# A change to a kernel

A Trainium2 kernel in raw Bass. Each change is traced through the code before it is run; then its result is given, and at the end why.

## The inputs

From the reference program:

~~~python
kernel_name = 'mk_adaln_attn_ffn_d1_seqx_r4_553b1d'
~~~

The reference program's inputs, by name, type and shape:

~~~text
x: float32 [8, 512, 256]
cond_1024: float32 [8, 256]
L0_cond_Wx: float32 [256, 256]
L0_cond_Wh: float32 [256, 256]
L0_cond_b: float32 [256]
L0_attn_A_log: float32 [64]
L0_attn_D: float32 [256]
L0_attn_C_re: float32 [256, 64]
L0_attn_C_im: float32 [256, 64]
L0_attn_log_dt: float32 [256]
L0_cond2_W_f: float32 [256, 256]
L0_cond2_b_f: float32 [256]
L0_cond2_W_i: float32 [256, 256]
L0_cond2_b_i: float32 [256]
L0_cond2_W_h: float32 [256, 256]
L0_cond2_b_h: float32 [256]
L0_ffn_router_w: float32 [256, 16]
L0_ffn_router_b: float32 [16]
L0_ffn_w_gate: float32 [16, 256, 352]
L0_ffn_w_up: float32 [16, 256, 352]
L0_ffn_w_down: float32 [16, 352, 256]
L0_ffn_sw_gate: float32 [256, 352]
L0_ffn_sw_up: float32 [256, 352]
L0_ffn_sw_down: float32 [352, 256]
~~~

## The kernel

This version passes the check below. Parts that the changes do not touch are left out, as marked.

~~~python
from contextlib import ExitStack
import concourse.bass as bass
from concourse import mybir
F32 = mybir.dt.float32
I32 = mybir.dt.int32
BF16 = mybir.dt.bfloat16
F32R = mybir.dt.float32r
ACT = mybir.ActivationFunctionType
ALU = mybir.AluOpType
AX = mybir.AxisListType
P = 128
B, S, D = 8, 512, 256
C = D // P
TB = S // P
R = B * TB
Q = 32
J = P // Q
W = D // J
FILL = 256
G = 8
NST = 64
NH = NST // Q
NG = D // J
CG = 4
NCH = NG // CG
F = 352
FT = [(0, 128), (128, 128), (256, 96)]
NE, K = 16, 2
# ... lines 29 to 31 left out
DX = D + 1
# ... lines 33 to 40 left out
TURNS = [[(0, t, 6, t) for t in range(4)], [(1, t, 7, t) for t in range(4)], [(c, 4, 6, c) for c in range(2)]]
EARLY = 2
def build(nc, x_tok, x_steps, h0_rec, h0_gate, wx_d, wh_d, b_rec_d, a_bc_d, a_q_d, dt_bc_d, dt_q_d, c_q_d, d_k_d,
# ... lines 44 to 48 left out
    with ExitStack() as ctx:
        def sb(name, shape, dt=F32):
            return ctx.enter_context(nc.sbuf_tensor(name, shape, dt))
        def sem(name):
            return ctx.enter_context(nc.semaphore(name))
        xtok = sb("xtok", [P, R, D])
        wx = sb("wx", [P, C, D])
        wh = sb("wh", [P, C, D])
        brow = sb("brow", [1, D])
        h0r = sb("h0r", [P, C, B])
# ... lines 59 to 64 left out
        d_k = sb("d_k", [P, NCH])
# ... lines 66 to 69 left out
        rw = sb("rw", [P, C, NE])
        rb = sb("rb", [P, NE])
        ident = sb("ident", [P, P])
        consts = sb("consts", [P, 8])
        iota_t = sb("iota_t", [P, P])
        tri = sb("tri", [P, 2, P])
# ... lines 76 to 81 left out
        xst = sb("xst", [P, 2, C, G, B])
        zt = sb("zt", [P, 2, W])
        hring = sb("hring", [P, 2 * G, C, B])
        shared = ExitStack()
        big = shared.enter_context(nc.sbuf_tensor("big", [P, R * D], F32))
        uT = big[:, :].rearrange("p (k t b) -> p k t b", k=C, b=B)
        hidT = big[:, :].rearrange("p (c r t) -> p c r t", c=C, t=P)
        tok = shared.enter_context(nc.sbuf_tensor("tok", [P, R * DX], F32))
        u_tok = tok[:, 0:R * D].rearrange("p (g j r) -> p g j r", j=J, r=R)
        hid_tok = tok[:, :].rearrange("p (r d) -> p r d", d=DX)
        mid = shared.enter_context(nc.sbuf_tensor("mid", [P, R * D], F32))
# ... lines 93 to 107 left out
        qx = part(6144, [2, CG * NH, P])
# ... lines 109 to 111 left out
        ysb = part(10240, [2, CG, P])
        ctmp = part(11264, [CG * NH, B])
        cblk = part(11328, [CG, NH, J])
        ksb = part(11392, [P])
        gbuf = part(0, [2, 8, 512])
        rt = part(0, [14, R * NE])
        sm = part(7168, [16, R])
        idx = arena[:, 7680:7680 + 4 * R].bitcast(I32).rearrange("p (k r) -> p k r", k=4)
        wt = part(7808, [2, R])
        lgT = part(8000, [2, 512])
        swg = part(9100, [C, F])
# ... lines 123 to 130 stand in the diff
        yo = arena[:, 0:2560].rearrange("p (z t d) -> p z t d", z=2, t=CT)
        ew = arena[:, 2560:2560 + 2 * EW].rearrange("p (z w) -> p z w", z=2)
        back = (big[:, :].rearrange("p (r d) -> p r d", d=D), tok[:, 0:R * D].rearrange("p (r d) -> p r d", d=D))
        shared.close()
        def place(name, shape, dt=F32R):
            return ctx.enter_context(nc.sbuf_tensor(name, shape, dt))
# ... lines 137 to 149 left out
        gate_of = lambda w: w[:, 0:C * F].rearrange("p (c f) -> p c f", c=C)
        up_of = lambda w: w[:, C * F:2 * C * F].rearrange("p (c f) -> p c f", c=C)
# ... lines 152 to 164 stand in the diff
        s_xs = [sem("s_xs0"), sem("s_xs1")]
        s_kst = sem("s_kst")
# ... lines 167 to 173 left out
        loads = ((wx, wx_d), (brow, b_rec_d), (tri, tri_d), (wh, wh_d), (h0r, h0_rec), (a_q, a_q_d), (dt_q, dt_q_d), (a_bc, a_bc_d),
                 (dt_bc, dt_bc_d), (c_q, c_q_d), (d_k, d_k_d), (consts, consts_d), (iota_t, iota_t_d))
# ... lines 176 to 181 stand in the diff
                sp.dma_start(xst[:, z], x_steps[z]).then_inc(s_xs[z], 16)
            for dst, src in loads:
# ... lines 184 to 187 left out
            kv = k_pad[:, P:2 * P].rearrange("(c q j) t -> j c q t", c=J, j=CG)
            def ahead(i, z):
                sp.wait_ge(s_xdone, 2 * i + z + 1)
                sp.dma_start(xst[:, z], x_steps[bass.ds(2 * i + 2 + z, 1)].rearrange("o p k t b -> (o p) k t b")).then_inc(s_xs[z], 16)
            with sp.Fori(0, NCH) as i:
                for z in range(2):
                    ahead(i, z)
                sp.wait_ge(s_kev, i + 1)
                for j in range(CG):
                    sp.dma_start(kv[j, :, bass.ds(i, 1)].rearrange("c q t -> (c q) t"), ksb[Q * j:Q * j + J]).then_inc(s_kst, 16)
                sp.dma_start(results[bass.ds(i * (K * N // NCH), K * N // NCH)].rearrange("(p t d) c -> p t (d c)", p=P, d=2), zero[:].unsqueeze(1).to_broadcast([P, K * N // NCH // P // 2, 2 * D])).then_inc(s_yz, 16)
            with sp.Fori(NCH, NCH + PIECES) as i:
                for z in range(2):
                    ahead(i, z)
                sp.dma_start(xtok[:, bass.ds(i * (R // PIECES) - NCH * (R // PIECES), R // PIECES)], x_tok[:, bass.ds(i * (R // PIECES) - NCH * (R // PIECES), R // PIECES)]).then_inc(s_x, 16)
# ... lines 203 to 207 left out
            sp.wait_ge(s_kst, 16 + 16 * CG * NCH)
            kt = bass.AP(k_pad.tensor, 1, [[1, P], [2 * P * NG, J], [2 * P, NG], [1, P]])
            def toeplitz(z, chunk):
                for g in range(CG):
                    sp.dma_start(tp[:, z, g, :, 0:P], kt[:, :, bass.ds(chunk * CG + g, 1), :].rearrange("p j o t -> p j (o t)")).then_inc(s_t0[z], 16)
# ... lines 213 to 216 left out
            with sp.Fori(1, NCH // 2) as i:
                for z in range(2):
                    sp.wait_ge(s_tmm, 2 * i + z - 1)
                    toeplitz(z, 2 * i + z)
            if stage == 1:
                sp.wait_ge(s_x1, NCH)
                sp.dma_start(out, xtok[:]).then_inc(s_out, 16)
                sp.wait_ge(s_out, 16)
                return
            if stage == 2:
                sp.wait_ge(s_hid, 2 * B)
                sp.dma_start(out.rearrange("p r d -> p (r d)"), big[:]).then_inc(s_out, 16)
                sp.wait_ge(s_out, 16)
                return
            sp.wait_ge(s_x1, NCH)
            sp.dma_start(swg, sh_gate).then_inc(s_sw, 16)
            sp.dma_start(swu, sh_up).then_inc(s_sw, 16)
            sp.dma_start(swd, sh_down).then_inc(s_sw, 16)
            def weights(z, e):
                sp.dma_start(gate_of(ew[:, z]), ex_gate[bass.ds(e, 1)].rearrange("o p c f -> (o p) c f")).then_inc(s_ew[z], 16)
                sp.dma_start(up_of(ew[:, z]), ex_up[bass.ds(e, 1)].rearrange("o p c f -> (o p) c f")).then_inc(s_ew[z], 16)
                sp.dma_start(down_of(ew[:, z]), ex_down[bass.ds(e, 1)].rearrange("o p c f -> (o p) c f")).then_inc(s_ew[z], 16)
            def inputs(z, e):
                sp.dma_start(xg[:, z], slots_in[bass.ds(e * CAP, CAP)].rearrange("(t p) d -> p t d", p=P)).then_inc(s_xg[z], 16)
# ... lines 241 to 253 left out
            for z in range(2):
                sp.wait_ge(s_yst[z], 8 * CT * NE)
            sp.wait_ge(s_edn, CT * NE)
# ... lines 257 to 259 left out
            for g in range(R // BACK):
                sp.wait_ge(s_comb, K * BACK * (g + 1))
                sp.dma_start(out[:, BACK * g:BACK * g + BACK], xtok[:, BACK * g:BACK * g + BACK]).then_inc(s_out, 16)
            sp.wait_ge(s_out, 16 * (R // BACK))
        @block.gpsimd
        def _(pool):
# ... lines 266 to 268 left out
            def decay_args(z, chunk, done):
                d = dta_q[:, bass.ds(CG * chunk, CG), :].rearrange("p g h -> p (g h)")
                pool.tensor_tensor(qx[:, z], d.unsqueeze(2).to_broadcast([P, CG * NH, P]), iota_t[:].unsqueeze(1).to_broadcast([P, CG * NH, P]), ALU.mult).then_inc(done, 1)
            def power_args(z, chunk):
                pool.tensor_tensor(tp[:, z, :, :, P:P + NST].rearrange("p g j n -> p (g j) n"), dt_bc[:, bass.ds(CG * chunk, CG), :].rearrange("p g j -> p (g j)").unsqueeze(2).to_broadcast([P, CG * J, NST]),
                                   a_bc[:].unsqueeze(1).to_broadcast([P, CG * J, NST]), ALU.mult).then_inc(s_pa, 1)
# ... lines 275 to 281 left out
            pool.wait_ge(s_kmm, NCH)
# ... lines 283 to 287 left out
            def conv_args(s, z):
                pool.wait_ge(s_zero, 1)
                pool.wait_ge(s_tmm, s + 1)
                power_args(z, s + 2)
                pool.wait_ge(s_zero, 1)
                pool.wait_ge(s_qmm, 2 * s + 2)
# ... lines 294 to 299 left out
            def gate_products(n, b, z):
# ... lines 301 to 304 left out
                pool.tensor_tensor(v(4), v(0), v(2), ALU.mult).then_inc(s_ap, 1)
# ... lines 306 to 308 left out
                pool.tensor_tensor(v(5), v(1), v(2), ALU.mult).then_inc(s_ip, 1)
# ... lines 310 to 312 left out
                pool.tensor_tensor(v(5), v(5), v(3), ALU.mult).then_inc(s_new, 1)
# ... lines 314 to 317 left out
            def scaled_new(n, z):
# ... lines 319 to 321 left out
                pool.tensor_tensor(gbuf[:, z, 5], gbuf[:, z, 5], gbuf[:, z, 7], ALU.mult).then_inc(s_w, 1)
            def hidden_sum(n, b, z):
                pool.wait_ge(s_zero, 1)
                pool.wait_ge(s_cs, n + 1)
                pool.tensor_tensor(hidT[:, z, bass.ds(TB * b, TB), :].rearrange("p r t -> p (r t)"), gbuf[:, z, 7], gbuf[:, z, 6], ALU.add).then_inc(s_hid, 1)
# ... lines 327 to 331 left out
            hidden_sum(2 * B - 2, B - 1, 0)
            scaled_new(2 * B - 1, 1)
# ... lines 334 to 351 stand in the diff
            for k in range(K):
                if k >= 1:
                    pool.wait_ge(s_sc, 16 * R * k)
                pool.tensor_copy(hid_tok[:, :, D], rows_to[:, k]).then_inc(s_rows, 1)
                pool.wait_ge(s_rows, k + 1)
                for r in range(R):
                    pool.indirect_dma_start(out=slots_in[:, :], out_offset=bass.IndirectOffsetOnAxis(ap=idx[:, k, r:r + 1], axis=0),
                                            in_=hid_tok[:, r, :], in_offset=None, bounds_check=NE * CAP - 1, oob_is_err=False).then_inc(s_sc, 16)
            def weights_lo(i, z, wait):
                pool.wait_ge(s_zero, 1)
                pool.wait_ge(s_whi, 2 * i + z + 1)
                if wait:
# ... lines 364 to 379 left out
            pool.wait_ge(s_smm, 3 * B)
            pool.wait_ge(s_yz, 16 * NCH)
            weights_lo(0, 0, False)
            for e in range(NE):
                expert(e // 2, e % 2, e < 2, e + 1 < NE)
        @block.tensor
        def _(pe):
            pe.wait_ge(s_ps0, 1)
            pe.wait_ge(s_zero, 1)
            zero16 = zero[:].bitcast(BF16)
            def keep_up(columns):
                nc.tensor.matmul(ps[:, 6, 0:columns], zero16[:, 0:P], zero16[:, 0:columns], start=True, stop=True)
            def kernel_sums():
                for h in range(NH):
                    for j in range(CG):
                        last = nc.tensor.matmul(ps[Q * j:Q * j + J, 2, 0:P], cblk[:, j, h], qx[:, 0, NH * j + h], start=h == 0, stop=h == NH - 1, tile_position=(0, Q * j))
                last.then_inc(s_kmm, 1)
            def xpart(bank, t):
                for k in range(C):
                    for j in range(J):
                        nc.tensor.matmul(ps[Q * j:Q * j + B, bank, t * W:(t + 1) * W], xst[:, bank, k, t], wx[:, k, j * W:(j + 1) * W],
                                         start=t == 0 and k == 0, stop=False, skip_group_check=True, tile_position=(0, Q * j))
                for j in range(J):
                    last = nc.tensor.matmul(ps[Q * j:Q * j + B, bank, t * W:(t + 1) * W], tri[0:1, 1, 0:B], brow[:, j * W:(j + 1) * W],
                                            start=False, stop=False, skip_group_check=True, tile_position=(0, Q * j))
                return last
            for _ in range(WARM):
                keep_up(512)
            pe.wait_ge(s_const, LOADED)
            pe.wait_ge(s_xs[0], 16)
            for t in range(G):
                last = xpart(0, t)
            last.then_inc(s_xdone, 1)
# ... lines 413 to 420 stand in the diff
                    last.then_inc(s_sum, 1)
                    if more:
                        if t == 0:
                            pe.wait_ge(s_xs[1 - bank], 16 * i + 16 + 16 * bank)
                        last = xpart(1 - bank, t)
                        if t == G - 1:
                            last.then_inc(s_xdone, 1)
                    if kernel and n == 11:
                        pe.wait_ge(s_ps0, 1)
# ... lines 430 to 434 left out
            with pe.Fori(0, NCH) as i:
                for bank in range(2):
                    steps(i, bank, True, True)
            with pe.Fori(NCH, IT - 1) as i:
                for bank in range(2):
                    steps(i, bank, True, False)
            for bank in range(2):
                steps(IT - 1, bank, bank == 0, False)
            pe.wait_ge(s_hist, 2 * IT)
            pe.wait_ge(s_late, LATE)
            n = 0
            for tb in range(TB):
# ... lines 447 to 453 stand in the diff
                        n += 1
            def own_block(s, z, wait):
                pe.wait_ge(s_ust, s + 1)
                pe.wait_ge(s_pe, s + 1)
                pe.wait_ge(s_t0[z], 8 * CG * (s - z) + 16 * CG)
                for g in range(CG):
                    if wait and g % 2 == 0:
                        pe.wait_ge(s_y, 2 * s - 3 + g // 2)
                    o = (g % 2) * (P + NST)
# ... lines 463 to 467 left out
                last.then_inc(s_tmm, 1)
                keep_up(128)
            def carried(s, z):
                pe.wait_ge(s_ps0, 1)
                pe.wait_ge(s_xc, s + 1)
                pe.wait_ge(s_qe, s + 1)
                for g in range(CG):
# ... lines 475 to 479 left out
                    if g % 2 == 1:
                        last.then_inc(s_qmm, 1)
                    keep_up(128)
            def by_time(s, z, wait):
                pe.wait_ge(s_y, 2 * s + 2)
                if wait:
                    pe.wait_ge(s_x1, s - 1)
                for g in range(CG):
                    last = nc.tensor.transpose(ps[:, 4 + z, g * P:(g + 1) * P], ysb[:, z, g], ident[:])
# ... lines 489 to 495 stand in the diff
            for s in (2, 3):
                own_block(s, s % 2, True)
                carried(s - 1, 1 - s % 2)
                by_time(s - 2, s % 2, False)
            with pe.Fori(2, NCH // 2) as i:
# ... lines 501 to 509 left out
            def x1_turned(b):
                for c in range(C):
                    if b >= 4:
                        pe.wait_ge(s_hev, 2 * (b - 4) + c + 1)
# ... lines 514 to 518 left out
            def hid_turned(b):
                pe.wait_ge(s_hid, 2 * b + 2)
                for c in range(C):
                    if b + 3 < B:
                        pe.wait_ge(s_x1ev, 2 * (b + 3) + c + 1)
                    else:
                        pe.wait_ge(s_hev, 2 * (b - 1) + c + 1)
                    for tb in range(TB):
                        last = nc.tensor.transpose(ps[:, 6 + c, tb * P:(tb + 1) * P], hidT[:, c, 4 * b + tb, :], ident[:])
                    last.then_inc(s_htr, 1)
            pe.wait_ge(s_x1, NCH)
            x1_turned(0)
            for b in range(B):
# ... lines 532 to 534 left out
                for z in range(2):
                    if b >= 1:
                        pe.wait_ge(s_fic, 3 * (2 * b + z) - 3)
                    for q in range(3):
                        for c in range(C):
                            last = nc.tensor.matmul(ps[:, 3 * z + q, :], gw[:, q, c, z * P:(z + 1) * P], x1T[:, c, 4 * b:4 * b + 4, :].rearrange("p r t -> p (r t)"), start=c == 0, stop=c == C - 1)
# ... lines 541 to 585 stand in the diff
                    if u == 2:
                        pe.wait_ge(s_xev, 6 * i + 3 * z + 1)
                    for c, t, bank, at in TURNS[u]:
                        last = nc.tensor.transpose(ps[:, bank, at * P:(at + 1) * P], xg[:, z, t, c * P:(c + 1) * P], ident[:])
                    last.then_inc(s_xtr, 1)
            def expert(i, z, first, more):
                pe.wait_ge(s_xev, 6 * i + 3 * z + 3)
                pe.wait_ge(s_wlo, 2 * i + z + 1)
                for m in range(6):
                    hf, f = m // 3, m % 3
                    f0, fw = FT[f]
# ... lines 597 to 625 left out
        def _(act):
            act.preload_act_table(ACT.Tanh)
# ... lines 628 to 630 left out
            nc.scalar.activation(dt_bc[:], dt_bc[:], ACT.Exp).then_inc(s_dtm, 1)
            nc.scalar.activation(dt_q[:], dt_q[:], ACT.Exp).then_inc(s_dtm, 1)
            act.wait_ge(s_dta, 1)
# ... lines 634 to 641 stand in the diff
                        last = nc.scalar.activation(qx[:, 0, n - 2], qx[:, 0, n - 2], ACT.Exp, scale=-1.0)
                        if n == 1 + CG * NH:
                            last.then_inc(s_kqe, 1)
            with act.Fori(0, NCH) as i:
# ... lines 646 to 677 stand in the diff
            def x1_out(b):
                for c in range(C):
                    act.wait_ge(s_zero, 1)
                    act.wait_ge(s_x1tr, 2 * b + c + 1)
                    nc.scalar.activation(x1T[:, c, bass.ds(TB * b, TB), :], ps[:, 6 + c, :].rearrange("p (r t) -> p r t", r=TB), ACT.Copy).then_inc(s_x1ev, 1)
            def gates(n, z, wait):
                act.wait_ge(s_gmm, n + 1)
                if wait:
# ... lines 686 to 688 left out
            def hid_out(b):
                for c in range(C):
                    act.wait_ge(s_zero, 1)
                    act.wait_ge(s_htr, 2 * b + c + 1)
                    nc.scalar.activation(hid_tok[:, bass.ds(TB * b, TB), c * P:(c + 1) * P], ps[:, 6 + c, :].rearrange("p (r d) -> p r d", r=TB), ACT.Copy).then_inc(s_hev, 1)
# ... lines 694 to 703 left out
                    gates(2 * b + z, z, True)
                hid_out(b - 2)
# ... lines 706 to 730 stand in the diff
                for p in parts:
                    at = (gate_of, up_of, down_of)[p]
                    last = nc.scalar.activation(at(ew_hi[:, z]), at(ew[:, z]), ACT.Copy)
                if 2 in parts:
                    last.then_inc(s_whi, 1)
            def inputs_hi(i, z, units):
                for u in units:
                    act.wait_ge(s_xtr, 6 * i + 3 * z + u + 1)
                    c, t, bank, at = TURNS[u][0]
# ... lines 740 to 745 left out
            def expert(i, z, first, more):
                def product_hi(m):
                    hf, f = m // 3, m % 3
                    fw = FT[f][1]
                    act.wait_ge(s_eact, 12 * i + 6 * z + m + 1)
                    nc.scalar.activation(eact_hi[0:fw, f, hf * HALF:(hf + 1) * HALF], eprod[0:fw, m % 2], ACT.Copy).then_inc(s_ehi, 1)
                def results_out(t):
# ... lines 753 to 755 left out
                    nc.scalar.activation(yo[:, z, t], ps[:, 4 + (z + t) % 2, 0:D], ACT.Copy).then_inc(s_eev, 1)
                for m in range(6):
                    fw = FT[m % 3][1]
# ... lines 759 to 761 left out
                    nc.scalar.activation(esil[0:fw, m % 2], ps[0:fw, m % 2, 0:HALF], ACT.Silu).then_inc(s_esil, 1)
# ... lines 763 to 778 left out
            with act.Fori(1, NE // 2 - 1) as i:
                for z in range(2):
                    expert(i, z, False, True)
            for z in range(2):
                expert(NE // 2 - 1, z, False, z == 0)
        @block.vector
        def _(dve):
            chain = [0]
            def link(ins):
                ins.then_inc(s_c, 1)
                chain[0] = chain[0] + 1
                dve.wait_ge(s_c, chain[0])
# ... lines 791 to 797 stand in the diff
                c = c_q[:, bass.ds(CG * i, CG), :].rearrange("p g h -> p (g h)")
                nc.vector.tensor_tensor(cblk.rearrange("p g h j -> p (g h) j"), c.unsqueeze(2).to_broadcast([P, CG * NH, J]), consts[:, 0:J].unsqueeze(1).to_broadcast([P, CG * NH, J]), ALU.mult).then_inc(s_kc, 1)
            def kernel_out(i):
                dve.wait_ge(s_kmm, i + 1)
                dve.wait_ge(s_kst, 16 * CG * i + 16)
                nc.vector.tensor_scalar(ksb[:, 1:P], ps[:, 2, 1:P], 1.0, None, ALU.mult)
# ... lines 804 to 815 stand in the diff
                    if n == G:
                        keep(i, 0)
# ... lines 818 to 821 left out
                keep(i, 1)
            with dve.Fori(0, NCH) as i:
# ... lines 824 to 839 stand in the diff
                dve.wait_ge(s_tmm, chunk + 1)
                for hb in range(2):
                    last = nc.vector.transpose(stt[:, z].rearrange("p (hb gn) r -> p hb (gn r)", hb=2)[:, hb].rearrange("p (g n) -> p g n", g=2),
                                               ps[:, 2 * z + hb, 0:2 * (P + NST)].rearrange("p (g t) -> p g t", g=2)[:, :, P:P + NST])
                link(last)
                sv = stt[:, z].rearrange("p n (b t) -> p n b t", t=TB)
                lv = lam[:, bass.ds(CG * chunk, CG), :].rearrange("p g h -> p (g h)").unsqueeze(2).to_broadcast([P, CG * NH, B])
                for tb in range(1, TB - 1):
                    link(nc.vector.tensor_tensor(ctmp, sv[:, :, :, tb - 1], lv, ALU.mult))
                    link(nc.vector.tensor_tensor(sv[:, :, :, tb], sv[:, :, :, tb], ctmp, ALU.add))
                cv = c_q[:, bass.ds(CG * chunk, CG), :].rearrange("p g h -> p (g h)").unsqueeze(2).unsqueeze(3).to_broadcast([P, CG * NH, B, TB - 1])
                nc.vector.tensor_tensor(xc[:, z].rearrange("p n (b t) -> p n b t", t=TB)[:, :, :, 1:TB], sv[:, :, :, 0:TB - 1], cv, ALU.mult).then_inc(s_xc, 1)
            def add_x(chunk, z):
                dve.wait_ge(s_ytr, chunk + 1)
                for j in range(J):
# ... lines 855 to 861 stand in the diff
            for z in range(2):
                states(z, z)
# ... lines 864 to 867 left out
            with dve.Fori(1, NCH // 2 - 1) as i:
# ... lines 869 to 882 left out
            def sums(n, z):
                dve.wait_ge(s_w, n + 1)
                nc.vector.tensor_tensor_scan(gbuf[:, z, 7], gbuf[:, z, 5], zeros, 0.0, ALU.add, ALU.add).then_inc(s_cs, 1)
# ... lines 886 to 890 left out
            def products(n, b, z):
# ... lines 892 to 894 left out
                nc.vector.tensor_tensor_scan(v(7)[:, ::-1], v(4)[:, ::-1], zeros, 1.0, ALU.mult, ALU.add).then_inc(s_q, 1)
# ... lines 896 to 913 left out
            def shared_sum(b):
                dve.wait_ge(s_sdn, b + 1)
                dve.wait_ge(s_hadd, 2 * b + 2)
# ... lines 917 to 923 left out
            dve.wait_ge(s_ltr, 1)
# ... lines 925 to 944 left out
            nc.vector.tensor_tensor(v(9), v(4), v(5), ALU.add).then_inc(s_cnt, 1)
# ... lines 946 to 967 left out
            for b in range(1, B):
                if b >= EARLY:
                    for f, (f0, fw) in enumerate(FT):
                        nf = 3 * b + f
                        dve.wait_ge(s_ssil, nf + 1)
                        dve.wait_ge(s_sdn, b)
                        nc.vector.tensor_tensor(sact3[0:fw, f], ssil[0:fw, nf % 2], ps[0:fw, 2 + nf % 2, :], ALU.mult).then_inc(s_sact, 1)
                shared_sum(b)
            def inputs_lo(i, z):
                for u, tiles in enumerate(TURNS):
                    dve.wait_ge(s_xhi, 6 * i + 3 * z + u + 1)
                    c, t, bank, at = tiles[0]
# ... lines 980 to 986 left out
            def expert(i, z, first, more):
                def product_lo(m):
                    hf, f = m // 3, m % 3
                    fw = FT[f][1]
                    dve.wait_ge(s_ehi, 12 * i + 6 * z + m + 1)
                    at = slice(hf * HALF, (hf + 1) * HALF)
                    nc.vector.tensor_tensor(eact_lo[0:fw, f, at], eprod[0:fw, m % 2], eact_hi[0:fw, f, at].bitcast(F32), ALU.subtract).then_inc(s_elo, 1)
                for m in range(6):
                    fw = FT[m % 3][1]
# ... lines 996 to 998 left out
                    nc.vector.tensor_tensor(eprod[0:fw, m % 2], esil[0:fw, m % 2], ps[0:fw, 2 + m % 2, 0:HALF], ALU.mult).then_inc(s_eact, 1)
# ... lines 1000 to 1012 left out
            for g in range(R // BACK):
                dve.wait_ge(s_back[g], 16 * K)
                for k in range(K):
                    for r in range(BACK * g, BACK * g + BACK):
                        if k >= 1:
                            dve.wait_ge(s_comb, K * BACK * g + (k - 1) * BACK + r % BACK + 1)
                        nc.vector.scalar_tensor_tensor(xtok[:, r], back[k][:, r], wt[:, k, r:r + 1], xtok[:, r], ALU.mult, ALU.add).then_inc(s_comb, 1)
STAGE = 0
def kernel(x, cond_1024, L0_cond_Wx, L0_cond_Wh, L0_cond_b, L0_attn_A_log, L0_attn_D, L0_attn_C_re, L0_attn_C_im,
# ... lines 1022 to 1039 left out
    d_k = np.zeros((J, Q, NCH), f32)
# ... lines 1041 to 1047 left out
    tri = np.stack([np.triu(np.ones((P, P)), 1), np.ones((P, P))], 1).astype(f32)
# ... lines 1049 to 1089 left out
~~~

## The check

Each version is built for the chip and then run in the instruction-level simulator with its race detector on. The run must end, and the outputs must be finite and agree with the reference within bounds. A version can fail by a data race, a semaphore race, a deadlock, NaN or inf, wrong values, a read of memory that it has not written, or a refusal by the build. The simulator fills memory that was never written with NaN and refuses most reads of bytes that still belong to an earlier tile.

## Change 1, to the kernel above

~~~diff
--- before.py
+++ after.py
@@ -123,8 +123,9 @@
         swu = part(9804, [C, F])
         swd = part(10508, [3, D])
         sact3 = mid[:, 6416:7952].rearrange("p (f t) -> p f t", f=3)
-        sup = mid[:, 3840:4864].rearrange("p (z t) -> p z t", z=2)
         ssil = part(8000, [2, 512])
+        early_sil = mid[:, 0:1536].rearrange("p (z t) -> p z t", z=3)
+        early_up = mid[:, 2576:4112].rearrange("p (z t) -> p z t", z=3)
         xg = mid[:, 0:XG].rearrange("p (z t d) -> p z t d", z=2, t=CT)
         esil = mid[:, 5136:5776].rearrange("p (z t) -> p z t", z=2)
         eprod = mid[:, 5776:6416].rearrange("p (z t) -> p z t", z=2)
@@ -152,13 +153,13 @@
         down_of = lambda w: w[:, 2 * C * F:EW].rearrange("p (f d) -> p f d", f=3)
         ps = ctx.enter_context(nc.psum_tensor("ps", [P, 8, 512], F32))
         names = """s_const s_x s_ps0 s_zero s_dtm s_dta s_lam s_kq s_kqe s_kc s_kmm s_kev s_sum s_zt s_h s_xdone s_hist
-            s_utr s_uev s_ust s_pa s_pe s_qa s_qe s_tmm s_st s_xc s_qmm s_y s_ytr s_x1 s_c s_out
+            s_utr s_uev s_uea s_ust s_pa s_pe s_qa s_qe s_tmm s_st s_xc s_qmm s_y s_ytr s_x1 s_c s_out
             s_x1tr s_x1ev s_gmm s_fic s_r s_ap s_ip s_new s_q s_w s_cs s_hid s_htr s_hev s_hadd s_lg s_lge s_ltr s_z s_e s_cnt s_rank s_idx
             s_sw s_smm s_ssil s_sact s_sdn s_sacc s_sc s_zf
             s_yz s_rows s_dest s_xtr s_xhi s_xev s_whi s_wlo s_emm s_esil s_eact s_ehi s_elo s_edn s_eev s_comb""".split()
         sems = {n: sem(n) for n in names}
         (s_const, s_x, s_ps0, s_zero, s_dtm, s_dta, s_lam, s_kq, s_kqe, s_kc, s_kmm, s_kev, s_sum, s_zt, s_h, s_xdone, s_hist,
-         s_utr, s_uev, s_ust, s_pa, s_pe, s_qa, s_qe, s_tmm, s_st, s_xc, s_qmm, s_y, s_ytr, s_x1, s_c, s_out,
+         s_utr, s_uev, s_uea, s_ust, s_pa, s_pe, s_qa, s_qe, s_tmm, s_st, s_xc, s_qmm, s_y, s_ytr, s_x1, s_c, s_out,
          s_x1tr, s_x1ev, s_gmm, s_fic, s_r, s_ap, s_ip, s_new, s_q, s_w, s_cs, s_hid, s_htr, s_hev, s_hadd, s_lg, s_lge, s_ltr, s_z, s_e, s_cnt, s_rank, s_idx,
          s_sw, s_smm, s_ssil, s_sact, s_sdn, s_sacc, s_sc, s_zf,
          s_yz, s_rows, s_dest, s_xtr, s_xhi, s_xev, s_whi, s_wlo, s_emm, s_esil, s_eact, s_ehi, s_elo, s_edn, s_eev, s_comb) = [sems[n] for n in names]
@@ -176,6 +177,14 @@
         late = ((ident, ident_d), (h0g, h0_gate), (gw, gate_w), (gb, gate_b), (rw, router_w), (rb, router_b),
                 (resets, resets_d), (iota_e, iota_e_d), (rows_to, rows_to_d))
         LOADED, LATE = 16 * len(loads), 16 * len(late)
+        def u_out(engine, copy, half, done):
+            for n in range(half, 2 * C * TB, 2):
+                tb, k, bq = n // (2 * C), n // 2 % C, n % 2
+                engine.wait_ge(s_utr, n + 1)
+                for j in range(J):
+                    last = copy(u_tok[:, Q * k:Q * k + Q, j, :].rearrange("p g (b t) -> p g b t", t=TB)[:, :, 4 * bq:4 * bq + 4, tb],
+                                ps[:, 2 + n % 4, :].rearrange("p (b j g) -> p j g b", b=4, j=J)[:, j])
+                last.then_inc(done, 1)
         @block.sync
         def _(sp):
             for z in range(2):
@@ -334,18 +343,23 @@
             hidden_sum(2 * B - 1, B - 1, 1)
             if stage == 2:
                 return
-            for n in range(2 * B):
-                b, c = n // 2, n % 2
-                pool.wait_ge(s_hev, n + 1)
-                pool.tensor_tensor(xtok[:, 4 * b:4 * b + 4, c * P:(c + 1) * P], xtok[:, 4 * b:4 * b + 4, c * P:(c + 1) * P],
-                                   hid_tok[:, 4 * b:4 * b + 4, c * P:(c + 1) * P], ALU.add).then_inc(s_hadd, 1)
-            for b in range(EARLY):
+            def add_hidden(b):
+                for c in range(C):
+                    pool.wait_ge(s_hev, 2 * b + c + 1)
+                    pool.tensor_tensor(xtok[:, 4 * b:4 * b + 4, c * P:(c + 1) * P], xtok[:, 4 * b:4 * b + 4, c * P:(c + 1) * P],
+                                       hid_tok[:, 4 * b:4 * b + 4, c * P:(c + 1) * P], ALU.add).then_inc(s_hadd, 1)
+            def early_products(b):
                 for f, (f0, fw) in enumerate(FT):
-                    nf = 3 * b + f
-                    pool.wait_ge(s_ssil, nf + 1)
+                    pool.wait_ge(s_ssil, 3 * b + f + 1)
                     if b >= 1:
                         pool.wait_ge(s_sdn, b)
-                    pool.tensor_tensor(sact3[0:fw, f], ssil[0:fw, nf % 2], sup[0:fw, nf % 2], ALU.mult).then_inc(s_sact, 1)
+                    pool.tensor_tensor(sact3[0:fw, f], early_sil[0:fw, f], early_up[0:fw, f], ALU.mult).then_inc(s_sact, 1)
+            early_products(0)
+            for b in range(B // 2):
+                add_hidden(b)
+            early_products(1)
+            for b in range(B // 2, B):
+                add_hidden(b)
             pool.wait_ge(s_zf, 16 * NE)
             pool.wait_ge(s_idx, 1)
             pool.wait_ge(s_late, LATE)
@@ -413,8 +427,8 @@
             def steps(i, bank, more, kernel):
                 for t in range(G):
                     n = bank * G + t
-                    pe.wait_ge(s_h, 2 * G * i + n + 1)
                     for k in range(C):
+                        pe.wait_ge(s_h, 4 * G * i + 2 * n + k + 1)
                         for j in range(J):
                             last = nc.tensor.matmul(ps[Q * j:Q * j + B, bank, t * W:(t + 1) * W], hring[:, (n - 1) % (2 * G), k], wh[:, k, j * W:(j + 1) * W],
                                                     start=False, stop=True, skip_group_check=True, tile_position=(0, Q * j))
@@ -447,7 +461,7 @@
                 for k in range(C):
                     for bq in range(2):
                         if n >= 4:
-                            pe.wait_ge(s_uev, n - 3)
+                            pe.wait_ge((s_uev, s_uea)[n % 2], (n - 4) // 2 + 1)
                         for b in range(4):
                             last = nc.tensor.transpose(ps[:, 2 + n % 4, b * P:(b + 1) * P], uT[:, k, S - (tb + 1) * P:S - tb * P, 4 * bq + b], ident[:])
                         last.then_inc(s_utr, 1)
@@ -489,7 +503,8 @@
                 last.then_inc(s_ytr, 1)
                 for _ in range(2):
                     keep_up(512)
-            pe.wait_ge(s_uev, 16)
+            pe.wait_ge(s_uev, 8)
+            pe.wait_ge(s_uea, 8)
             own_block(0, 0, False)
             own_block(1, 1, False)
             carried(0, 0)
@@ -541,45 +556,56 @@
                     last.then_inc(s_gmm, 1)
                 if b >= 2:
                     hid_turned(b - 2)
-            hid_turned(B - 2)
-            hid_turned(B - 1)
             if stage == 2:
                 return
             pe.wait_ge(s_fic, 6 * B)
-            for b in range(B):
-                for c in range(C):
-                    last = nc.tensor.matmul(ps[Q * (b % J):Q * (b % J) + NE, b // J, :].rearrange("p (r t) -> p r t", r=TB), rw[:, c], hidT[:, c, 4 * b:4 * b + 4, :],
-                                            start=c == 0, stop=c == C - 1, tile_position=(0, Q * (b % J)))
-            last.then_inc(s_lg, 1)
-            pe.wait_ge(s_lge, 1)
-            pe.wait_ge(s_hev, 2 * B)
-            for q in range(2):
-                for tb in range(TB):
-                    last = nc.tensor.transpose(ps[:, 6 + q, tb * P:(tb + 1) * P], lgT[:, q, tb * P:(tb + 1) * P], ident[:])
-            last.then_inc(s_ltr, 1)
             pe.wait_ge(s_sw, 48)
-            nf = 0
-            for b in range(B):
-                for f, (f0, fw) in enumerate(FT):
-                    if nf >= 2:
-                        pe.wait_ge(s_sact, nf - 1)
-                    for h, w in enumerate((swg, swu)):
-                        for c in range(C):
-                            last = nc.tensor.matmul(ps[0:fw, 2 * h + nf % 2, :], w[:, c, f0:f0 + fw], hidT[:, c, 4 * b:4 * b + 4, :].rearrange("p r t -> p (r t)"), start=c == 0, stop=c == C - 1)
-                    last.then_inc(s_smm, 1)
-                    nf += 1
-                pe.wait_ge(s_sact, nf)
+            def shared_gate_up(b, f, gate, up):
+                f0, fw = FT[f]
+                for w, bank in ((swg, gate), (swu, up)):
+                    for c in range(C):
+                        last = nc.tensor.matmul(ps[0:fw, bank, :], w[:, c, f0:f0 + fw], hidT[:, c, 4 * b:4 * b + 4, :].rearrange("p r t -> p (r t)"), start=c == 0, stop=c == C - 1)
+                last.then_inc(s_smm, 1)
+            def shared_down(b):
+                pe.wait_ge(s_sact, 3 * b + 3)
                 if b >= 1:
                     pe.wait_ge(s_sacc, b)
                 for tb in range(TB):
                     for f, (f0, fw) in enumerate(FT):
                         last = nc.tensor.matmul(ps[:, 4 + tb // 2, (tb % 2) * D:(tb % 2 + 1) * D], sact3[0:fw, f, tb * P:(tb + 1) * P], swd[0:fw, f], start=f == 0, stop=f == 2)
                 last.then_inc(s_sdn, 1)
-                if b == 0:
+            for f in range(3):
+                shared_gate_up(0, f, *((0, 2), (1, 3), (4, 5))[f])
+            hid_turned(B - 2)
+            hid_turned(B - 1)
+            pe.wait_ge(s_hev, 2 * B)
+            for b in range(B):
+                for c in range(C):
+                    last = nc.tensor.matmul(ps[Q * (b % J):Q * (b % J) + NE, 6 + b // J, :].rearrange("p (r t) -> p r t", r=TB), rw[:, c], hidT[:, c, 4 * b:4 * b + 4, :],
+                                            start=c == 0, stop=c == C - 1, tile_position=(0, Q * (b % J)))
+            last.then_inc(s_lg, 1)
+            pe.wait_ge(s_lge, 1)
+            for q in range(2):
+                for tb in range(TB):
+                    last = nc.tensor.transpose(ps[:, 6 + q, tb * P:(tb + 1) * P], lgT[:, q, tb * P:(tb + 1) * P], ident[:])
+            last.then_inc(s_ltr, 1)
+            for b in range(B):
+                if b >= 1:
+                    for f in range(3):
+                        nf = 3 * b + f
+                        if b < EARLY:
+                            pe.wait_ge(s_ssil, nf - 1)
+                        else:
+                            pe.wait_ge(s_sact, nf - 1)
+                        shared_gate_up(b, f, nf % 2, 2 + nf % 2)
+                if b == 1:
                     pe.wait_ge(s_cnt, 1)
                     for h in range(2):
                         last = nc.tensor.matmul(ps[:, 6 + h, :], tri[:, h], rt[:, 9], start=True, stop=True)
                     last.then_inc(s_rank, 1)
+                if b == 0:
+                    pe.wait_ge(s_ssil, 3)
+                shared_down(b)
             def inputs_turned(i, z, units):
                 pe.wait_ge(s_xg[z], 16 * i + 16)
                 for u in units:
@@ -634,8 +660,9 @@
             nc.scalar.activation(lam[:], dta_q[:], ACT.Exp, scale=-float(P)).then_inc(s_lam, 1)
             def steps(i, kernel):
                 for n in range(2 * G):
-                    act.wait_ge(s_zt, 2 * G * i + n + 1)
-                    nc.scalar.activation(hring[:, n], zt[:, n % 2].rearrange("p (k q) -> p k q", k=C)[:, :, 0:B], ACT.Tanh).then_inc(s_h, 1)
+                    for k in range(C):
+                        act.wait_ge(s_zt, 4 * G * i + 2 * n + k + 1)
+                        nc.scalar.activation(hring[:, n, k], zt[:, n % 2, k * Q:k * Q + B], ACT.Tanh).then_inc(s_h, 1)
                     if kernel and 2 <= n < 2 + CG * NH:
                         if n == 2:
                             act.wait_ge(s_kq, i + 1)
@@ -646,32 +673,35 @@
                 steps(i, True)
             with act.Fori(NCH, S // G // 2) as i:
                 steps(i, False)
+            u_out(act, lambda to, v: nc.scalar.activation(to, v, ACT.Copy), 1, s_uea)
             def powers(s, z):
                 act.wait_ge(s_pa, s + 1)
                 nc.scalar.activation(tp[:, z, :, :, P:P + NST], tp[:, z, :, :, P:P + NST], ACT.Exp, scale=consts[:, 4:5]).then_inc(s_pe, 1)
             def decays(s, z):
                 act.wait_ge(s_qa, s + 1)
                 nc.scalar.activation(qx[:, z], qx[:, z], ACT.Exp, scale=-1.0).then_inc(s_qe, 1)
-            def sums_out(s, z, wait):
-                if wait:
+            def sums_out(s, z, hb, wait):
+                if wait and hb == 0:
                     act.wait_ge(s_ytr, s - 1)
-                for hb in range(2):
-                    act.wait_ge(s_qmm, 2 * s + hb + 1)
-                    nc.scalar.activation(ysb[:, z, 2 * hb:2 * hb + 2], ps[:, 2 * z + hb, 0:2 * (P + NST)].rearrange("p (g t) -> p g t", g=2)[:, :, 0:P], ACT.Copy).then_inc(s_y, 1)
+                act.wait_ge(s_qmm, 2 * s + hb + 1)
+                nc.scalar.activation(ysb[:, z, 2 * hb:2 * hb + 2], ps[:, 2 * z + hb, 0:2 * (P + NST)].rearrange("p (g t) -> p g t", g=2)[:, :, 0:P], ACT.Copy).then_inc(s_y, 1)
             for z in range(2):
                 powers(z, z)
                 decays(z, z)
             for s in range(2):
-                sums_out(s, s, False)
+                sums_out(s, s, 0, False)
                 powers(s + 2, s)
+                sums_out(s, s, 1, False)
                 decays(s + 2, s)
             with act.Fori(1, NCH // 2 - 1) as i:
                 for z in range(2):
-                    sums_out(2 * i + z, z, True)
+                    sums_out(2 * i + z, z, 0, True)
                     powers(2 * i + z + 2, z)
+                    sums_out(2 * i + z, z, 1, True)
                     decays(2 * i + z + 2, z)
             for z in range(2):
-                sums_out(NCH - 2 + z, z, True)
+                for hb in range(2):
+                    sums_out(NCH - 2 + z, z, hb, True)
             if stage == 1:
                 return
             act.preload_act_table(ACT.Sigmoid)
@@ -706,25 +736,32 @@
             for z in range(2):
                 gates(2 * B - 2 + z, z, True)
             hid_out(B - 3)
+            if stage == 2:
+                return
+            def shared_silu(nf):
+                fw = FT[nf % 3][1]
+                act.wait_ge(s_smm, nf + 1)
+                if nf >= 3 * EARLY:
+                    act.wait_ge(s_sact, nf - 1)
+                    nc.scalar.activation(ssil[0:fw, nf % 2], ps[0:fw, nf % 2, :], ACT.Silu).then_inc(s_ssil, 1)
+                    return
+                if nf >= 3:
+                    act.wait_ge(s_sact, nf - 2)
+                gate, up = ((0, 2), (1, 3), (4, 5))[nf] if nf < 3 else (nf % 2, 2 + nf % 2)
+                nc.scalar.activation(early_sil[0:fw, nf % 3], ps[0:fw, gate, :], ACT.Silu)
+                nc.scalar.activation(early_up[0:fw, nf % 3], ps[0:fw, up, :], ACT.Copy).then_inc(s_ssil, 1)
+            for nf in range(3):
+                shared_silu(nf)
             hid_out(B - 2)
             hid_out(B - 1)
-            if stage == 2:
-                return
             act.wait_ge(s_lg, 1)
             act.wait_ge(s_hid, 2 * B)
-            nc.scalar.activation(lgT, ps[:, 0:2, :], ACT.Copy).then_inc(s_lge, 1)
+            nc.scalar.activation(lgT, ps[:, 6:8, :], ACT.Copy).then_inc(s_lge, 1)
             act.wait_ge(s_z, 1)
             nc.scalar.activation(rt[:, 1], rt[:, 1], ACT.Exp).then_inc(s_e, 1)
             act.preload_act_table(ACT.Silu)
-            for nf in range(3 * B):
-                fw = FT[nf % 3][1]
-                act.wait_ge(s_smm, nf + 1)
-                if nf >= 2:
-                    act.wait_ge(s_sact, nf - 1)
-                silu = nc.scalar.activation(ssil[0:fw, nf % 2], ps[0:fw, nf % 2, :], ACT.Silu)
-                if nf < 3 * EARLY:
-                    silu = nc.scalar.activation(sup[0:fw, nf % 2], ps[0:fw, 2 + nf % 2, :], ACT.Copy)
-                silu.then_inc(s_ssil, 1)
+            for nf in range(3, 3 * B):
+                shared_silu(nf)
             def weights_hi(i, z, parts):
                 if 0 in parts:
                     act.wait_ge(s_ew[z], 48 * i + 48)
@@ -791,7 +828,7 @@
             nc.vector.memset(ps[:, 0:4], 0.0).then_inc(s_ps0, 1)
             dve.wait_ge(s_const, LOADED)
             nc.vector.memset(xc[:], 0.0)
-            nc.vector.tensor_copy(hring[:, 2 * G - 1], h0r[:]).then_inc(s_h, 1)
+            nc.vector.tensor_copy(hring[:, 2 * G - 1], h0r[:]).then_inc(s_h, 2)
             dve.wait_ge(s_dtm, 4)
             nc.vector.tensor_tensor(dta_q[:], dt_q[:].unsqueeze(2).to_broadcast([P, NG, NH]), a_q[:].unsqueeze(1).to_broadcast([P, NG, NH]), ALU.mult).then_inc(s_dta, 1)
             def kernel_states(i):
@@ -804,12 +841,13 @@
                 nc.vector.tensor_tensor(ksb[:, 0:1], ps[:, 2, 0:1], d_k[:, bass.ds(i, 1)], ALU.add).then_inc(s_kev, 1)
             IT = S // G // 2
             def keep(i, half):
-                dve.wait_ge(s_h, 2 * G * i + G * half + G + 1)
+                dve.wait_ge(s_h, 4 * G * i + 2 * G * half + 2 * G + 2)
                 nc.vector.tensor_scalar(uT[:, :, bass.ds(i * (-2 * G) + (S - G - G * half), G), :], hring[:, G * half:G * half + G][:, ::-1].rearrange("p t k b -> p k t b"), 1.0, None, ALU.mult).then_inc(s_hist, 1)
             def turn(i, n):
                 dve.wait_ge(s_sum, 2 * G * i + n + 1)
                 bank, t = n // G, n % G
-                nc.vector.transpose(zt[:, n % 2], ps[:, bank, t * W:(t + 1) * W]).then_inc(s_zt, 1)
+                for k in range(C):
+                    nc.vector.transpose(zt[:, n % 2, k * Q:(k + 1) * Q], ps[:, bank, t * W + k * Q:t * W + (k + 1) * Q]).then_inc(s_zt, 1)
             def steps(i, kernel):
                 for n in range(2 * G):
                     turn(i, n)
@@ -824,16 +862,7 @@
                 steps(i, True)
             with dve.Fori(NCH, IT) as i:
                 steps(i, False)
-            n = 0
-            for tb in range(TB):
-                for k in range(C):
-                    for bq in range(2):
-                        dve.wait_ge(s_utr, n + 1)
-                        for j in range(J):
-                            last = nc.vector.tensor_copy(u_tok[:, Q * k:Q * k + Q, j, :].rearrange("p g (b t) -> p g b t", t=TB)[:, :, 4 * bq:4 * bq + 4, tb],
-                                                         ps[:, 2 + n % 4, :].rearrange("p (b j g) -> p j g b", b=4, j=J)[:, j])
-                        last.then_inc(s_uev, 1)
-                        n += 1
+            u_out(dve, lambda to, v: nc.vector.tensor_copy(to, v), 0, s_uev)
             def states(z, chunk):
                 nc.vector.tensor_scalar(ust[:, z].rearrange("p g j r -> p (g j r)"), u_tok[:, bass.ds(CG * chunk, CG)].rearrange("p g j r -> p (g j r)"), 1.0, None, ALU.mult).then_inc(s_ust, 1)
             def carry(chunk, z):
@@ -855,7 +884,8 @@
                     xv = xtok[:, :, bass.ds(NG * j + CG * chunk, CG)].rearrange("p r g -> p g r")
                     last = nc.vector.tensor_tensor(xv, ps[:, 4 + z, :].rearrange("p (g j r) -> p j g r", g=CG, j=J)[:, j], xv, ALU.add)
                 last.then_inc(s_x1, 1)
-            dve.wait_ge(s_uev, 16)
+            dve.wait_ge(s_uev, 8)
+            dve.wait_ge(s_uea, 8)
             dve.wait_ge(s_x, 16 * PIECES)
             PER = 5
             base = chain[0]
~~~

### Trace

1. Hunks in order.
- a. `sup` is removed; `early_sil` = `mid[0:1536]` and `early_up` = `mid[2576:4112]` are added.
- b, c. New semaphore `s_uea`.
- d. `u_out`: evacuation of banks `2 + n % 4` into `u_tok`, for n of one parity.
- e. Pool: `early_products(0)`, `add_hidden` 0..3, `early_products(1)`, `add_hidden` 4..7.
- f. PE `steps`: `s_h` wait per k.
- g, h. PE waits on `s_uev` and `s_uea`.
- i. PE: early gate/up for b=0 into banks 0 to 5, router logits move to banks 6 and 7, rank matmul moves to b=1.
- j. ACT: tanh per k.
- k. ACT: `u_out` for odd n; `sums_out` split by hb.
- l. ACT: `shared_silu`; `lgT` read from banks 6:8.
- m, n. DVE: `s_h` starts at 2, `keep` count changes, `turn` split per k.
- o, p. DVE: `u_out` for even n; waits on `s_uev` and `s_uea`.

2. Recurrence counts (f, j, m, n). W=64, G=8, C=2, so one trip holds 32 increments. With global step N = 16i+n, `s_h` = 2 + 2N + k + 1 after the tanh of (N,k). PE step N waits for 2N+k+1. For N=0 the values 1 and 2 are met by the initial +2. For N=1, k=0 the value 3 is the tanh of (0,0), which writes `hring[:, 0, 0]`, the operand read. For N=511, k=1 the value 1024 is the tanh of (510,1). `s_zt` after turn (N,k) is 2N+k+1, matching the ACT wait. `keep(0,0)` waits for 18 = 2+16 and `keep(0,1)` for 34 = 2+32, both whole halves. The counts agree.

3. Overwrite of `zt`. Turn N writes slot N%2 after `s_sum` ≥ N+1, which follows PE's wait on both tanh ops of step N-1. ACT runs in order, so those of N-2 are finished and the slot is free. The transposes are [128,32] blocks, and `zt[:, n%2, k*Q:k*Q+B]` is the old view.

4. Can PE write a bank while DVE still reads it? The PE k=0 matmuls of step N+1 now wait only on tanh (N,0), which waits only on `s_zt` ≥ 2N+1, the first transpose. The second transpose of turn N reads `ps[:, bank, t*W+32:t*W+64]` on all 128 partitions and raises `s_zt` to 2N+2. For N=0, PE step 1, k=0 writes `ps[Q*j:Q*j+B, 0, 64:128]` after `s_h` ≥ 3. That chain reaches back to the first transpose only. The second, reading bank 0 columns 32:64, is not ordered before the write. Bank and quadrants are the same; the columns differ. The Trainium skill, page "PSUM — Partial Sum Buffer", states that two engines on one bank and quadrant collide even at different addresses. Previously one transpose covered both halves and `s_h` followed it. The pair recurs at every step with t<7.

5. The other bank. After step N=8, PE issues `xpart(0, 0)` into bank 0, having waited on `s_h` ≥ 18, the tanh of (7,1), which follows both transposes of turn 7. That write is ordered. At t=7, step N+1 goes to the other bank, so no pair arises there. The unordered pair is confined to step 4.

6. `u_out` (d, g, h, k, o, p). n = 4tb+2k+bq as before, 16 in all. DVE takes banks 2 and 4, ACT banks 3 and 5, so they share no bank. PE n=4 waits `s_uev` ≥ 1 (n=0, bank 2), n=5 waits `s_uea` ≥ 1 (n=1, bank 3), n=15 waits `s_uea` ≥ 6 (n=11, bank 5). Each total is 8, matching the waits. The two engines write different b ranges of `u_tok`. ACT reading PSUM and writing fp32 SBUF is legal.

7. `sums_out` (k). The new order is hb0, `powers(s+2)`, hb1. `powers` waits on `s_pa` ≥ s+3, which Pool raises after `s_tmm` ≥ s+1. That increment comes from `own_block(s)`, whose `s_y` waits reach only 2s-2, from chunk s-2. The hb1 copy waits on `s_qmm` ≥ 2s+2 from `carried(s)`, issued after `own_block(s+1)`, which needs `s_pe` ≥ s+2, already given. The earlier Pool waits on `s_qmm` concern chunk s-1. No cycle appears.

8. Early shared expert (e, i, l). PE waits `s_fic` ≥ 48 and `s_sw` ≥ 48, then writes banks (0,2), (1,3), (4,5). `hidT` rows 0..3 were covered by `hid_turned(0)`'s wait on `s_hid`. ACT writes `early_sil` and `early_up` for nf 0..2 before Pool reads them at `s_ssil` ≥ f+1. What else occupies `mid` there, `x1T` possibly, is left out; ACT's writes follow `s_smm`, which follows all gate matmuls on PE. Pool's `early_products(0)` needs `s_ssil` 1..3, which do not depend on Pool's later work.

9. Router. `hid_turned(7)` waits `s_hev` ≥ 13 and 14, given by `hid_out(6)` after the three silus. `s_hev` ≥ 16 frees banks 6 and 7 before the logits, and `s_lge` precedes the transposes. The wait on `s_hid` ≥ 16 sits in `hid_turned(7)`. Ordered.

10. Bank reuse. `shared_down(0)` writes banks 4 and 5 after `s_ssil` ≥ 3. nf=3 writes banks 1 and 3 after `s_ssil` ≥ 2 (nf=1 read them), nf=4 writes 0 and 2 after 3, nf=5 writes 1 and 3 after 4. nf=6 waits `s_sact` ≥ 5, which implies `s_ssil` ≥ 5, nf=4 read. nf=7 waits 6, covering nf=5. ACT nf=3 waits `s_sact` ≥ 1 before rewriting slot 0. `ssil` aliases `lgT`; its first write at nf=6 follows `s_smm` ≥ 7, after the `lgT` transposes.

11. Cycle through Pool? `shared_sum(b)` needs `s_hadd` ≥ 2b+2; b=0 and 1 are covered by `add_hidden` 0..3. `early_products(1)` needs `s_sdn` ≥ 1 and `s_ssil` 4..6; ACT reaches those after `s_z` from DVE, which follows `s_ltr`. The DVE lines 925 to 944 and 946 to 967, including the position of `shared_sum(0)` against the `s_rank` wait, are left out. PE gives `s_rank` before waiting on `s_sacc` ≥ 1, so either position resolves.

12. Weighing. The counts and the later phases close on printed lines. The one unordered pair is step 4: the second DVE transpose of a turn against the next step's k=0 matmuls in the same bank and quadrants. It is met at step 1 of the recurrence, ahead of everything else. In time the transpose probably ends first, since a tanh lies between, and the bytes are disjoint, so values may be right; the Trainium skill does not say how the detector treats such a pair. By the bank and quadrant rule nothing orders it, and a PSUM bank conflict is the forecast.

Verdict before the run: it fails with a data race (chance of passing: 42 in 100).

### Result

The version failed with a data race.

~~~text
PsumBankConflict: PSUM bank conflict (core 0): PE WRITE(ps) and the earlier DVE READ(ps) both use PSUM bank 0, partitions 0-31, and nothing orders them: the earlier instruction is DVE instruction #6 and engine PE is only synchronized with DVE instructions through #5.
Prior Instruction I-5825 : DVE StreamTranspose out=[dt.float32@zt_set+32:[[128, 128], [1, 32]]] in=[dt.float32@ps_set+32:[[4096, 128], [1, 32]]]  update:S[s_zt]++1
Current Instruction I-1575 :  PE Matmult wait:S[s_h]>=R[PE_tmp_1572] out=[dt.float32@ps_set+64:[[4096, 8], [1, 64]]] in=[dt.float32@wh_set:[[512, 128], [1, 64]], dt.float32@hring_set:[[256, 128], [1, 8]]] start_tensor_calc=False stop_tensor_calc=True tile_size=(128, 32) tile_position=(0, 0) 
~~~

## Trying a fix

Step 4 found it: DVE #6 is turn 0's second transpose (`ps_set+32`), raising `s_zt` to 2; the Matmult at `ps_set+64` is step 1, k=0, synchronized through #5. PE needs `s_zt` at 2N before step N's first write wherever t > 0.

~~~diff
--- before.py
+++ after.py
@@ -429,4 +429,6 @@
                     n = bank * G + t
                     for k in range(C):
+                        if k == 0 and t > 0:
+                            pe.wait_ge(s_zt, 4 * G * i + 2 * n)
                         pe.wait_ge(s_h, 4 * G * i + 2 * n + k + 1)
                         for j in range(J):
~~~

Turn N-1 raises `s_zt` to 2N, so the wait orders both bank reads before step N's writes; later increments follow on DVE. At t=0 the previous turn read the other bank. Turn N-1 depends only on PE's earlier `s_sum`, so no cycle arises. The split tanh stays. The remaining risk is a later fault: left-out uses of `mid`, or the moved router and early expert phases. Chance of passing: 77 in 100.

The patched version passed the check.

The pass bears out the cause: the wait on `s_zt` orders the pair. The patched version was not run on a chip. It cures the fault, giving up the overlap of a turn's second transpose with the next k=0 matmuls wherever t > 0. Having ACT's k=0 tanh await both transposes would order it too, but would also give up the overlap of that tanh with the second transpose. "depends only on PE's earlier `s_sum`" is false: DVE also runs `keep(i, 0)` between turns. No cycle arises all the same: step N's k=1 wait on `s_h` already required `s_zt` at 2N.

## Why change 1 failed

The rule comes from the Trainium skill, page "PSUM — Partial Sum Buffer": two engines must not touch one bank and quadrant unordered, even at different columns. In the original kernel one transpose read all 64 columns before `s_zt` rose, which protected the same matmul line.

The rule is the chip's: an overlap in time gives status 1004 and wrong reads, but whether these two instructions overlap there was not run.

The trace in hindsight. Step 4 decided it. The result settles step 12's doubt: the detector refuses an unordered pair by bank and quadrant although the bytes are disjoint. Step 12's remark that the transpose "probably ends first" was a guess: the tanh it cites waits on the first transpose only, and the timing was not measured. Steps 7, 8 and 11 rested partly on left-out lines (the loops that call `conv_args`, `own_block` and `carried`, the layout of `mid`, the DVE routing code); the patch leaves that code alone and the patched version passed, which clears them in the simulator only. The trace named no second fault, and the run showed none.

To carry over. When one PSUM access is split into pieces that signal separately, check that every later access by another engine to the same bank and quadrant is ordered after every piece that touches them. Disjoint columns do not protect it.
